# A change to a kernel

A Trainium2 kernel in Tile. Each change is traced through the code before it is run; then its result is given, and at the end why.

## The inputs

From the reference program:

~~~python
kernel_name = 'mk_adj_resnorm_d2_adj_512_8be6e3'
def setup_inputs(seed: int = 0):
    np.random.seed(seed)
    _w = jnp.asarray
    def _rec_inputs():
        import jax
        import jax.numpy as jnp
        _gk = jax.random.key(seed)
        x = -0.001547 + 1.001 * jax.random.normal(jax.random.fold_in(_gk, 1), (128, 128, 512), jnp.float32)
        _w = (1.0 + jnp.arange(128, dtype=jnp.float32)) ** -0.5
        _w = _w / _w.mean()
        _pij = jnp.clip(0.125 * _w[:, None] * _w[None, :], 0.0, 1.0)
        _a = jax.random.uniform(jax.random.fold_in(_gk, 2), (128, 128)) < _pij
        _a = jnp.logical_or(_a, jnp.swapaxes(_a, -1, -2))
        _a = jnp.logical_or(_a, jnp.eye(128, dtype=bool))
        _af = _a.astype(jnp.float32)
        _af = _af * jax.random.uniform(jax.random.fold_in(_gk, 3), (128, 128), jnp.float32, 0.05, 0.237401)
        adj = _af
        return x, adj
    x, adj = _rec_inputs()
    def _L0_gnn_setup():
        import jax, jax.numpy as jnp
        import numpy as np
        key = jax.random.key(seed)
        k1, k2, k3, k4 = jax.random.split(key, 4)
        B, D, N = (4, 128, 512)
        scale = 1.0 / np.sqrt(2 * D)
        x = jax.random.normal(k1, (B, D, N), dtype=jnp.float32)
        W1 = jax.random.normal(k2, (D, D), dtype=jnp.float32) * scale
        W2 = jax.random.normal(k3, (D, D), dtype=jnp.float32) * scale
        b = jax.random.normal(k4, (D,), dtype=jnp.float32) * scale
        return {'x': x, 'W1': W1, 'W2': W2, 'b': b}
    _L0_gnn_all = _L0_gnn_setup()
    _L0_gnn_in = {k: v for k, v in _L0_gnn_all.items() if k in ('b', )}
    del _L0_gnn_all
    def _L1_gnn_setup():
        import jax, jax.numpy as jnp
        import numpy as np
        B, N, D, H = (16, 1025, 512, 8)
        LN_EPS = 1e-05
        def _make_mask(key, n):
            n_proto = n - 1
            adj = jax.random.bernoulli(key, 0.03, (n_proto, n_proto)).astype(jnp.float32)
            adj = jnp.clip(adj + adj.T + jnp.eye(n_proto, dtype=jnp.float32), 0.0, 1.0)
            mask = jnp.zeros((n, n), dtype=jnp.float32)
            mask = mask.at[0, :].set(1.0).at[:, 0].set(1.0)
            mask = mask.at[1:, 1:].set(adj)
            return mask
        key = jax.random.key(seed)
        ks = jax.random.split(key, 7)
        s = 1.0 / np.sqrt(D)
        return {'x': jax.random.normal(ks[0], (B, N, D), dtype=jnp.float32), 'w_qkv': jax.random.uniform(ks[1], (D, 3 * D), dtype=jnp.float32, minval=-s, maxval=s), 'w_proj': jax.random.uniform(ks[2], (D, D), dtype=jnp.float32, minval=-s, maxval=s), 'b_proj': jnp.zeros((D,), dtype=jnp.float32), 'ln_gamma': jnp.ones((D,), dtype=jnp.float32), 'ln_beta': jnp.zeros((D,), dtype=jnp.float32), 'attn_mask': _make_mask(ks[3], N)}
    _L1_gnn_all = _L1_gnn_setup()
    _L1_gnn_in = {k: v for k, v in _L1_gnn_all.items() if k in ('w_qkv', 'w_proj', 'b_proj', 'ln_gamma', 'ln_beta', )}
    del _L1_gnn_all
    return {
        "x": x,
        "adj": adj,
        "L0_gnn_b": _L0_gnn_in["b"],
        "L1_gnn_w_qkv": _L1_gnn_in["w_qkv"],
        "L1_gnn_w_proj": _L1_gnn_in["w_proj"],
        "L1_gnn_b_proj": _L1_gnn_in["b_proj"],
        "L1_gnn_ln_gamma": _L1_gnn_in["ln_gamma"],
        "L1_gnn_ln_beta": _L1_gnn_in["ln_beta"],
    }
~~~

## The kernel

This version passes the check below. Parts that the changes do not touch are left out, as marked.

~~~python
from contextlib import ExitStack
import concourse.bass as bass
import concourse.tile as tile
from concourse import mybir
from concourse.bass import ds, ts
from concourse.masks import make_identity
from concourse._compat import with_exitstack
F32 = mybir.dt.float32
AF = mybir.ActivationFunctionType
ALU = mybir.AluOpType
AX = mybir.AxisListType
@with_exitstack
# ... lines 13 to 24 left out
):
    nc = tc.nc
    B, P, D = x.shape
    H = 8
    HD = D // H
    KC = D // P
    G = 4
    GT = G * P
    HT = GT // 2
    HE = D // 2
    NG = B // G
    NP = H // 2
    Q = 4
    QS = P // Q
    LA = 10
    EPS = 1e-5
    SCALE = HD ** -0.5
    const = ctx.enter_context(tc.tile_pool(name="const", bufs=1))
    sb = ctx.enter_context(tc.tile_pool(name="sb", bufs=1))
    small = ctx.enter_context(tc.tile_pool(name="small", bufs=4))
    dram = ctx.enter_context(tc.tile_pool(name="dram", bufs=3, space=bass.MemoryType.DRAM))
    psum = ctx.enter_context(tc.tile_pool(name="psum", bufs=1, space=bass.MemoryType.PSUM))
    pin = tc.keep_in_program_order
# ... lines 48 to 52 left out
    pin(nc.sync.dma_start(out=adj_sb, in_=adj))
    bias0 = const.tile([P, 1], F32, name="bias0")
    pin(nc.sync.dma_start(out=bias0, in_=l0_b.unsqueeze(1)))
    def broadcast(queue, name, src):
        t = const.tile([P, D], F32, name=name)
        pin(queue.dma_start(out=t, in_=src.partition_broadcast(P)))
        return t
    xs, pairs = {}, {}
    def load(q, *queues):
        tag, bufs = ("o", 3) if 2 <= q <= 4 else ("x", 2)
        pairs[q] = t = sb.tile([P, 2, D], F32, tag=tag, name=f"x_{q}", bufs=bufs)
        for j, queue in enumerate(queues):
            pin(queue.dma_start(out=t[:, j], in_=x[2 * q + j]))
        if not queues:
            pin(nc.sync.dma_start(out=t, in_=x[ds(2 * q, 2)].rearrange("j p d -> p j d")))
        for j in range(2):
            xs[2 * q + j] = t[:, j]
    def weight_load(w, src, col1, col2, cols, width):
        rows = src.rearrange("(d c p) e -> d p c e", d=2, p=P)
        for i, d, col in ((0, 0, col1), (3, 0, col2), (1, 1, col1), (2, 1, col2)):
            pin(
                nc.sync.dma_start(
                    out=w[:, i, :, ds(cols, width)], in_=rows[d, :, :, ds(col + cols, width)]
                )
            )
    def weight_sums(w, cols, width):
        t = w[:, :, :, ds(cols, width)]
        b11, b21, b22, b12 = (t[:, i] for i in range(4))
        tt(nc.gpsimd, t[:, 4], b12, b11, ALU.subtract)
        tt(nc.gpsimd, t[:, 6], b22, b12, ALU.subtract)
        tt(nc.gpsimd, t[:, 5], b22, t[:, 4], ALU.subtract)
        tt(nc.gpsimd, t[:, 3], b21, t[:, 5], ALU.subtract)
    WQK = [P, 7, 2, D]
    wqk = sb.tile(WQK, F32, tag="wqk", name="wqk")
    wv = const.tile([P, 7, 2, HE], F32, name="wv")
    wp = const.tile([P, 7, 2, HE], F32, name="wp")
# ... lines 89 to 91 left out
    weight_load(wqk, w_qkv, 0, D, 0, HE)
    load(2)
    weight_load(wqk, w_qkv, 0, D, HE, HE)
# ... lines 95 to 102 left out
    pt0 = psum.tile([P, P], F32, tag="po", name="pt0")
# ... lines 104 to 107 left out
    class Unit:
        def __init__(self, name, lefts, mm, out):
            self.name, self.lefts, self.mm, self.out = name, lefts, mm, out
            self.banks, self.snaps = {}, {}
        def product(self, i):
            bank, first = {1: (1, True), 6: (1, False), 7: (1, False), 2: (2, True),
                           5: (3, True), 3: (3, False), 4: (4, True)}[i]
            if first:
                self.banks[bank] = psum.tile(
                    [P, 2, HT], F32, tag=f"b{bank}", name=f"b{bank}_{self.name}"
                )
            self.mm(self.banks[bank], i - 1, self.lefts[i], first)
        def snap(self, k):
            t = sb.tile([P, 2, HT], F32, tag=f"u{k}", name=f"u{k}_{self.name}")
            pin(nc.scalar.copy(t, self.banks[1]))
            self.snaps[k] = t
        def result(self, half, col):
            bank, k = {(0, 0): (2, 1), (0, 1): (3, 2), (1, 0): (4, 3), (1, 1): (3, 3)}[half, col]
            pin(
                nc.vector.tensor_tensor(
# ... lines 128 to 137 stand in the diff
            (s[2], a11, a21, ALU.subtract),
            (s[3], a12, s[1], ALU.subtract),
        )
    def run_sums(sums, eng=None):
        for dst, a, b, op in sums:
            tt(eng or nc.gpsimd, dst, a, b, op)
    def weight_stationary(w, cols):
        def mm(bank, i, left, first):
            for k in range(2):
                for c in range(2):
# ... lines 148 to 166 stand in the diff
                        skip_group_check=True,
                    )
        return mm
    NC = 6
    stat_of = {}
    def bn(src, mv, k):
        st = small.tile([P, 6], F32, tag="st", name=f"st_{k}_{mv.name}")
        pin(nc.vector.bn_stats(st, src))
        pin(nc.vector.bn_aggr(mv[:, k], st))
    def finish_stats(mv, keys):
        n = len(keys)
        if n == 0:
            return
        sh = small.tile([P, NC], F32, tag="sh", name=f"sh_{mv.name}")
        pin(nc.vector.tensor_scalar(sh[:, :n], mv[:, :n, 0], -1.0, None, ALU.mult))
        rs = small.tile([P, NC], F32, tag="rs", name=f"rs_{mv.name}")
        pin(nc.gpsimd.tensor_scalar(rs[:, :n], mv[:, :n, 1], EPS, None, ALU.add))
        tt(nc.gpsimd, rs[:, :n], rs[:, :n], mhalf.to_broadcast([P, n]), ALU.pow)
        tt(nc.gpsimd, sh[:, :n], sh[:, :n], rs[:, :n], ALU.mult)
        for k, key in enumerate(keys):
            stat_of[key] = rs[:, k : k + 1], sh[:, k : k + 1]
# ... lines 188 to 194 stand in the diff
    def l0_max(f):
        amax = small.tile([P, 1], F32, tag="amax", name=f"amax_{f}")
        pin(nc.vector.tensor_reduce(amax, pas.pop(f), AX.X, ALU.max))
        rr[f] = small.tile([P, 1], F32, tag="r", name=f"r_{f}")
        pin(nc.vector.tensor_scalar(rr[f], amax, bias0, 0.0, ALU.add, ALU.max))
    def l0_add(f):
        pin(nc.scalar.activation(xs[f], xs[f], AF.Identity, bias=rr.pop(f)))
    def l0_norm(f):
# ... lines 203 to 209 stand in the diff
        for j in range(2):
            pin(
                nc.vector.transpose(
                    xts[q][:, :, :, j].rearrange("p q c b -> p c q b"),
                    xs[2 * q + j].rearrange("p (c q a) -> p c q a", c=KC, q=Q),
                )
            )
    def l0_transpose_pe(f):
        g, h, j = place(f)
        ps = psum.tile([P, KC, P], F32, tag=f"pss{j % 2}", name=f"pt_{f}")
# ... lines 220 to 236 stand in the diff
        t = pairs[q]
        tt(nc.gpsimd, t, t, be_bc.unsqueeze(1).to_broadcast([P, 2, D]), ALU.add)
    def l0_spill(q):
        spill[q] = dram.tile([P, 2, D], F32, tag="spill", name=f"spill_{q}", bufs=14)
# ... lines 241 to 249 stand in the diff
            qk[g, q, h] = sb.tile(
                [P, 2, 2, HT], F32, tag=f"qk{h}", name=f"qk_{g}_{q}_{h}", bufs=2 + h
# ... lines 252 to 262 stand in the diff
        g, j = divmod(b, G)
        return g, j // 2, j % 2
    def scores(b, banks=("pss0", "pss1")):
        g, h, jj = place(b)
        pss[b] = [
            psum.tile([P, NP, P], F32, tag=tag, name=f"pss{par}_{b}")
            for par, tag in enumerate(banks)
# ... lines 270 to 276 stand in the diff
        for par in range(2):
            pin(
                nc.vector.scalar_tensor_tensor(
                    s[:, par],
                    pss[b][par],
                    SCALE,
                    mask.unsqueeze(1).to_broadcast([P, NP, P]),
                    ALU.mult,
                    ALU.add,
# ... lines 286 to 289 left out
        nmax[b] = small.tile([P, H], F32, tag="nmax", name=f"nmax_{b}")
        pin(nc.vector.tensor_reduce(nmax[b], prob[b], AX.X, ALU.max, negate=True))
    def softmax_exp(b, heads=range(H)):
        if 0 in heads:
            psums[b] = small.tile([P, H], F32, tag="sums", name=f"sums_{b}")
# ... lines 295 to 304 left out
    def softmax_div(b):
        rec = small.tile([P, H], F32, tag="rec", name=f"rec_{b}")
        pin(nc.vector.reciprocal(rec, psums.pop(b)))
        p = prob[b]
        tt(nc.vector, p, p, rec.unsqueeze(2).to_broadcast([P, H, P]), ALU.mult)
    us, hops = {}, {}
    def prob_transpose(b):
        us[b] = u = sb.tile([P, Q, H, QS], F32, tag="pu", name=f"pu_{b}", bufs=2)
        pin(
            nc.vector.transpose(
                u.rearrange("p q h b -> p h q b"),
                prob.pop(b).rearrange("p h (q a) -> p h q a", q=Q),
            )
        )
    def prob_write(b):
        hops[b] = dram.tile([Q, QS, Q, H * QS], F32, tag="hop", name=f"hop_{b}")
        pin(
            nc.sync.dma_start(
                out=hops[b].rearrange("i a q f -> (i a) (q f)"),
                in_=us.pop(b).rearrange("p q h b -> p (q h b)"),
            )
        )
    def prob_read(b):
        hop = hops.pop(b)
        pT[b] = sb.tile([P, Q, H, QS], F32, tag="pT", name=f"pT_{b}", bufs=2)
        for q in range(Q):
            pin(
                nc.sync.dma_start(
                    out=pT[b][ds(q * QS, QS)].rearrange("a i h b -> a i (h b)"),
                    in_=hop[:, :, q].rearrange("i a f -> a i f"),
                )
            )
    def prob_move(b):
        prob_transpose(b)
        prob_write(b)
        prob_read(b)
    def attend(b, tag="po"):
        g, h, jj = place(b)
        v, t = vs[g, h], pT.pop(b)
        pos[b] = psum.tile([P, NP, P], F32, tag=tag, name=f"po_{b}")
        for pr in range(NP):
            for par in range(2):
                pe(
                    pos[b][ds(par * HD, HD), pr],
                    lhsT=v[:, jj, ds((2 * pr + par) * HD, HD)],
                    rhs=t[:, :, par * NP + pr],
                    start=True,
                    stop=True,
                )
    def attend_copy(b):
        g, h, jj = place(b)
        if jj == 0:
            oT[g, h] = sb.tile([P, KC, HT], F32, tag="oT", name=f"oT_{g}_{h}", bufs=2)
        pin(nc.scalar.copy(oT[g, h][:, :, ts(jj, P)], pos.pop(b)))
# ... lines 359 to 371 stand in the diff
        pin(nc.sync.dma_start(out=w, in_=w_proj.rearrange("(c p) e -> p c e", p=P)))
        return w, t[:, 2:].rearrange("p a b e -> p (a b) e")
    def add_bias(dst, cols):
        pe(dst, lhsT=ones, rhs=bp_bc[0:1, cols], start=False, stop=True, skip_group_check=True)
    def last_project(b, w, tag):
        g, h, jj = place(b)
        ps = psum.tile([P, D], F32, tag=tag, name=f"pp_{b}")
        for c in range(KC):
            pe(
                ps,
                lhsT=oT[g, h][:, c, ts(jj, P)],
# ... lines 383 to 387 left out
        add_bias(ps, slice(0, D))
        os_[b] = ps
    zs, xr = {}, {}
    def o_of(b):
        g, h, jj = place(b)
        return os_[b] if b in os_ else os_[g, h][:, jj]
    def tail_bias(q):
        g, h = divmod(q, 2)
        t = os_[g, h]
        tt(nc.gpsimd, t, t, bp_bc.unsqueeze(1).to_broadcast([P, 2, D]), ALU.add)
    def tail_reload(q):
        xr[q] = sb.tile([P, 2, D], F32, tag="xr", name=f"xr_{q}", bufs=2)
        pin(nc.sync.dma_start(out=xr[q], in_=spill.pop(q)))
        for j in range(2):
            rs_[2 * q + j] = xr[q][:, j]
    def tail_reload_one(b, place):
        rs_[b] = place
        pin(nc.sync.dma_start(out=place, in_=spill[b // 2][:, b % 2]))
    rs_, zp = {}, {}
    def tail_inner(q):
        zp[q] = sb.tile([P, 2, D], F32, tag="z", name=f"z_{q}")
        for j in range(2):
            b = 2 * q + j
            normalize(zp[q][:, j], o_of(b), ("o", b))
            zs[b] = rs_[b]
    def tail_residual(q):
        z, r, (g, h) = zp.pop(q), xr.pop(q), divmod(q, 2)
        rs_pair[q] = r
        tt(nc.gpsimd, z, z, ga_bc.unsqueeze(1).to_broadcast([P, 2, D]), ALU.mult)
        tt(nc.gpsimd, z, z, os_[g, h], ALU.add)
        tt(nc.gpsimd, r, r, z, ALU.add)
    def tail_outer(q):
        for b in (2 * q, 2 * q + 1):
            normalize(zs[b], zs[b], ("z", b))
    def tail_store(q):
        pair = rs_pair.pop(q)
        pin(nc.sync.dma_start(out=out[ds(2 * q, 2)].rearrange("j p d -> p j d"), in_=pair))
    rs_pair, ends = {}, {}
    class Rows:
        def __getitem__(self, b):
            return o_of(b)
# ... lines 429 to 435 stand in the diff
        if q not in ends:
            ends[q] = sb.tile([P, 2, D], F32, tag=tag, name=f"zl_{q}", bufs=bufs)
        zs[b] = ends[q][:, j]
    def tail_inner_one(b):
        z_tile(b)
        normalize(zs[b], o_of(b), ("o", b))
    def tail_residual_one(b):
        tt(nc.gpsimd, zs[b], zs[b], ga_bc, ALU.mult)
        tt(nc.gpsimd, zs[b], zs[b], o_of(b), ALU.add)
        tt(nc.gpsimd, zs[b], zs[b], rs_.pop(b), ALU.add)
    def tail_fused(b, mean):
        z_tile(b)
        z, o, (rs, _) = zs[b], o_of(b), stat_of.pop(("o", b))
        stt = nc.vector.scalar_tensor_tensor
        pin(stt(z, o, mean, ga_bc, ALU.subtract, ALU.mult))
        pin(stt(z, z, rs, o, ALU.mult, ALU.add))
        tt(nc.vector, z, z, rs_.pop(b), ALU.add)
    def tail_outer_one(b):
        z = zs.pop(b)
        normalize(z, z, ("z", b))
        pin(nc.sync.dma_start(out=out[b], in_=z))
    def stats(name, *items):
        mv = small.tile([P, NC, 2], F32, tag="mv", name=f"mv_{name}")
        for k, (kind, b) in enumerate(items):
            bn({"o": o_of, "z": zs.get, "y": xs.get}[kind](b), mv, k)
        finish_stats(mv, items)
        return mv
    for f, tag in enumerate(("pa", "po", "b3", "b4")):
        l0_mm(f, tag)
    mv = [small.tile([P, NC, 2], F32, tag="mv", name=f"mv_first_{k}") for k in range(2)]
    for f in range(G):
        l0_max(f)
        l0_add(f)
        if f > 0:
            bn(xs[f - 1], mv[(f - 1) // 2], (f - 1) % 2)
        if f == 2:
            finish_stats(mv[0], [("y", 0), ("y", 1)])
    bn(xs[3], mv[1], 1)
    finish_stats(mv[1], [("y", 2), ("y", 3)])
    weight_sums(wqk, 0, HE)
# ... lines 476 to 482 stand in the diff
    load(4)
# ... lines 484 to 489 stand in the diff
        l0_beta(q)
        l0_spill(q)
    cur.result(0, 0)
    cur.product(6)
    cur.snap(2)
    cur.product(5)
    for f, tag in zip(range(G, 2 * G), ("pa", "po", "pss0", "pss1")):
        l0_mm(f, tag)
    for f in range(G, 2 * G):
        l0_max(f)
        l0_add(f)
    cur.product(4)
    cur.product(7)
    stats("second", *(("y", f) for f in range(G, 2 * G)))
    before = cur
    cur = qk_unit(0, 1)
    load(5)
    weight_load(wp, w_proj, 0, HE, 0, HE)
    ga_bc = broadcast(nc.sync, "ga_bc", ln_gamma)
    bp_bc = broadcast(nc.sync, "bp_bc", b_proj)
    weight_sums(wv, 0, HE)
    before.snap(3)
    before.result(1, 1)
# ... lines 513 to 521 stand in the diff
    for f in range(G + 2, 2 * G):
        l0_norm(f)
    cur.product(6)
    cur.snap(2)
# ... lines 526 to 534 stand in the diff
        l0_add(f)
    for q in range(2, 4):
        l0_spill(q)
    cur.product(4)
    cur.product(7)
    stats("third", ("y", 8), ("y", 9))
# ... lines 541 to 547 stand in the diff
        n = p + 4 if p + 4 < B // 2 else None
        f = p + 5 if p + 5 < B // 2 else None
        ta, tb, to = tails(p)
        mv = small.tile([P, NC, 2], F32, tag="mv", name=f"mv_{p}")
        keys = []
        def one(kind, src, q):
            for t in (2 * q, 2 * q + 1):
                bn(src[t], mv, len(keys))
                keys.append((kind, t))
        if p > 0:
            attend(a - 2)
            before.snap(3)
            attend_copy(a - 2)
            attend(b - 2, "pa")
            attend_copy(b - 2)
            scores(a)
            scores(b, ("po", "pa"))
        else:
            before.snap(3)
        before.result(1, 1)
        if ph == 0 and p > 0:
            run_sums(xsums[2:3])
# ... lines 570 to 633 stand in the diff
            for j in range(2):
                l0_mm(2 * f + j, f"pss{j}")
        if to is not None:
# ... lines 637 to 668 stand in the diff
        second.result(0, 0)
        second.product(4)
# ... lines 671 to 676 stand in the diff
        if ph == 1 and g + 2 < NG:
            xsums = x_sums(g + 2)
# ... lines 679 to 849 stand in the diff
    for t in (L - 1, L - 7, L - 6, L):
        tail_outer_one(t)
_INS = [
    "x",
    "adj",
    "L0_gnn_b",
    "L1_gnn_w_qkv",
    "L1_gnn_w_proj",
    "L1_gnn_b_proj",
# ... lines 859 to 862 left out
def kernel(**inputs):
# ... lines 864 to 870 left out
    for name in _INS:
        a = _np.ascontiguousarray(inputs[name])
        arrays[f"in_{name}_dram"] = a
        args.append(
            nc.dram_tensor(
                f"in_{name}_dram", a.shape, _mybir.dt.from_np(a.dtype), kind="ExternalInput"
            ).ap()
        )
    for i, (shape, dtype) in enumerate(_OUTS):
        dt = _mybir.dt.from_np(_np.dtype(dtype))
        args.append(nc.dram_tensor(f"out_{i}_dram", shape, dt, kind="ExternalOutput").ap())
# ... lines 882 to 884 left out
    got = tuple(r.results[0][f"out_{i}_dram"] for i in range(len(_OUTS)))
    return got[0]
~~~

## The check

Each version is built for the chip and then run in the instruction-level simulator with its race detector on. The run must end, and the outputs must be finite and agree with the reference within bounds. A version can fail by a data race, a semaphore race, a deadlock, NaN or inf, wrong values, a read of memory that it has not written, or a refusal by the build. The simulator fills memory that was never written with NaN and refuses most reads of bytes that still belong to an earlier tile. Tile gives a tile its slot at its first write; tiles of one tag take their slots in the order in which the code first writes them, while other ready work may be reordered; a deadlock over slots is found when the kernel is built.

## Change 1, to the kernel above

~~~diff
--- before.py
+++ after.py
@@ -128,10 +128,8 @@
                     self.out[half, col], self.banks[bank], self.snaps[k], ALU.add
                 )
             )
-    def left_sums(name, a11, a12, a21, a22):
-        s = [
-            sb.tile([P, 2, HT], F32, tag=f"{name[0]}s{k}", name=f"s{k}_{name}") for k in range(1, 5)
-        ]
+    def left_sums(name, shape, a11, a12, a21, a22):
+        s = [sb.tile(shape, F32, tag=f"{name[0]}s{k}", name=f"s{k}_{name}") for k in range(1, 5)]
         return dict(zip((1, 2, 3, 4, 5, 6, 7), (a11, a12, s[3], a22, s[0], s[1], s[2]))), (
             (s[0], a21, a22, ALU.add),
             (s[1], s[0], a11, ALU.subtract),
@@ -148,19 +146,19 @@
                     pe(
                         bank[:, k],
                         lhsT=w[:, i, c, ds(cols + k * P, P)],
-                        rhs=left[:, c],
+                        rhs=left[:, :, c],
                         start=first and k == 0 and c == 0,
                         stop=True,
                         skip_group_check=True,
                     )
         return mm
-    def tokens_stationary(w):
+    def tokens_stationary(w, cut):
         def mm(bank, i, left, first):
             for k in range(2):
                 for c in range(2):
                     pe(
                         bank[:, k],
-                        lhsT=left[:, c, ts(k, P)],
+                        lhsT=cut(left, c, k),
                         rhs=w[:, i, c],
                         start=first and k == 0 and c == 0,
                         stop=True,
@@ -188,7 +186,7 @@
     def normalize(dst, src, key):
         rs, sh = stat_of.pop(key)
         pin(nc.scalar.activation(dst, src, AF.Identity, bias=sh, scale=rs))
-    pas, rr, xts, x1T, spill = {}, {}, {}, {}, {}
+    pas, rr, xts, xhops, x1T, spill = {}, {}, {}, {}, {}, {}
     def l0_mm(f, tag="pa"):
         pas[f] = psum.tile([P, D], F32, tag=tag, name=f"pa_{f}")
         pe(pas[f], lhsT=adjT, rhs=xs[f], start=True, stop=True)
@@ -203,7 +201,7 @@
         normalize(xs[f], xs[f], ("y", f))
     def x1T_tile(g):
         if g not in x1T:
-            x1T[g] = sb.tile([P, 2, KC, 2, Q, QS], F32, tag="x1T", name=f"x1T_{g}", bufs=2)
+            x1T[g] = sb.tile([P, 2, Q, KC, 2, QS], F32, tag="x1T", name=f"x1T_{g}", bufs=2)
         return x1T[g]
     def l0_transpose(q):
         xts[q] = sb.tile([P, Q, KC, 2, QS], F32, tag="xt", name=f"xt_{q}", bufs=2)
@@ -220,17 +218,27 @@
         for c in range(KC):
             pin(nc.tensor.transpose(ps[:, c], xs[f][:, ts(c, P)], ident))
         pin(
-            nc.vector.tensor_copy(x1T_tile(g)[:, h, :, j].rearrange("p c i b -> p c (i b)"), ps)
+            nc.vector.tensor_copy(
+                x1T_tile(g)[:, h, :, :, j].rearrange("p i c b -> p c i b"),
+                ps.rearrange("p c (i b) -> p c i b", i=Q),
+            )
         )
-    def l0_move(q, parts):
+    def l0_write(q):
+        xhops[q] = dram.tile([Q, QS, Q, KC * 2 * QS], F32, tag="xhop", name=f"xhop_{q}")
+        pin(
+            nc.sync.dma_start(
+                out=xhops[q].rearrange("i a q f -> (i a) (q f)"),
+                in_=xts.pop(q).rearrange("p q c j b -> p (q c j b)"),
+            )
+        )
+    def l0_read(q):
         g, h = divmod(q, 2)
-        t = x1T_tile(g)[:, h].rearrange("p c j i b -> p (c j) i b")
-        for k in parts:
-            i, r = divmod(k, Q)
+        hop = xhops.pop(q)
+        for r in range(Q):
             pin(
                 nc.sync.dma_start(
-                    out=t[ds(r * QS, QS), :, i],
-                    in_=xts[q][ds(i * QS, QS), r].rearrange("p c j b -> p (c j) b"),
+                    out=x1T_tile(g)[ds(r * QS, QS), h].rearrange("a i c j b -> a i (c j b)"),
+                    in_=hop[:, :, r].rearrange("i a f -> a i f"),
                 )
             )
     def l0_beta(q):
@@ -241,9 +249,9 @@
         pin(nc.sync.dma_start(out=spill[q], in_=pairs.pop(q)))
     x_lefts, qk, vs = {}, {}, {}
     def x_sums(g):
-        t = x1T[g].rearrange("p h c j i b -> p h c (j i b)")
-        blocks = [t[:, h, ds(2 * d, 2)] for h in range(2) for d in range(2)]
-        x_lefts[g], sums = left_sums(f"x_{g}", *blocks)
+        t = x1T[g].rearrange("p h i c j b -> p h i c (j b)")
+        blocks = [t[:, h, :, ds(2 * d, 2)] for h in range(2) for d in range(2)]
+        x_lefts[g], sums = left_sums(f"x_{g}", [P, Q, 2, 2 * QS], *blocks)
         return sums
     def qk_unit(g, q):
         for h in range(2):
@@ -252,11 +260,15 @@
             )
         out = {(h, c): qk[g, q, h][:, c] for h in range(2) for c in range(2)}
         return Unit(f"qk_{g}_{q}", x_lefts[g], weight_stationary(wqk, 2 * q * P), out)
+    def x_cut(left, c, k):
+        return left[:, :, c, ds(k * QS, QS)]
+    def o_cut(left, c, k):
+        return left[:, c, ts(k, P)]
     def v_unit(g):
         for h in range(2):
             vs[g, h] = sb.tile([P, 2, D], F32, tag="v", name=f"v_{g}_{h}", bufs=2)
         out = {(h, c): vs[g, h][:, :, ds(c * HE, HE)] for h in range(2) for c in range(2)}
-        return Unit(f"v_{g}", x_lefts.pop(g), tokens_stationary(wv), out)
+        return Unit(f"v_{g}", x_lefts.pop(g), tokens_stationary(wv, x_cut), out)
     pss, prob, psums, pT, pos, oT = {}, {}, {}, {}, {}, {}
     nmax = {}
     def place(b):
@@ -270,7 +282,8 @@
         ]
         for pr in range(NP):
             for par in range(2):
-                t = qk[g, pr // 2, h][ds(par * HD, HD), :, pr % 2, ts(jj, P)]
+                t = qk[g, pr // 2, h][ds(par * HD, HD), :, pr % 2]
+                t = t.rearrange("p s (i j b) -> p s i j b", i=Q, j=2)[:, :, :, jj]
                 pe(pss[b][par][:, pr], lhsT=t[:, 0], rhs=t[:, 1], start=True, stop=True)
     def softmax_max(b):
         s = sb.tile([P, 2, NP, P], F32, tag="s", name=f"s_{b}", bufs=2)
@@ -359,13 +372,14 @@
     o_lefts, os_ = {}, {}
     def o_sums(g):
         blocks = [oT[g, h][:, ds(2 * d, 2)] for h in range(2) for d in range(2)]
-        o_lefts[g], sums = left_sums(f"o_{g}", *blocks)
+        o_lefts[g], sums = left_sums(f"o_{g}", [P, 2, HT], *blocks)
         return sums
     def o_unit(g):
         for h in range(2):
-            os_[g, h] = sb.tile([P, 2, D], F32, tag="o", name=f"o_{g}_{h}", bufs=3)
+            tag, bufs = ("x", 2) if g == NG - 2 else ("o", 3)
+            os_[g, h] = sb.tile([P, 2, D], F32, tag=tag, name=f"o_{g}_{h}", bufs=bufs)
         out = {(h, c): os_[g, h][:, :, ds(c * HE, HE)] for h in range(2) for c in range(2)}
-        return Unit(f"o_{g}", o_lefts[g], tokens_stationary(wp), out)
+        return Unit(f"o_{g}", o_lefts[g], tokens_stationary(wp, o_cut), out)
     def last_load():
         t = sb.tile(WQK, F32, tag="wqk", name="wlast")
         w = t[:, :2].rearrange("p a b e -> p (a b) e")
@@ -429,7 +443,7 @@
     o_rows = Rows()
     def z_tile(b):
         q, j = divmod(b, 2)
-        tag, bufs = {58: ("x", 2), 59: ("x", 2), 60: ("z", 1), 61: ("xt", 2)}.get(q, ("xs", 1))
+        tag, bufs = {58: ("xt", 2), 59: ("xt", 2), 60: ("z", 1), 61: ("qk0", 2)}.get(q, ("xs", 1))
         if tag == "xs":
             zs[b] = sb.tile([P, D], F32, tag=f"xs{b - B + G + 1}", name=f"z_{b}")
             return
@@ -476,7 +490,7 @@
     weight_sums(wqk, HE, HE)
     for f in range(G):
         l0_norm(f)
-    for f in range(G):
+    for f in range(2):
         l0_transpose_pe(f)
     sums = x_sums(0)
     cur = qk_unit(0, 0)
@@ -484,6 +498,8 @@
     weight_load(wv, w_qkv, 2 * D, 2 * D + HE, 0, HE)
     cur.product(1)
     cur.snap(1)
+    for f in range(2, G):
+        l0_transpose_pe(f)
     cur.product(2)
     run_sums(sums, nc.vector)
     for q in range(2):
@@ -513,9 +529,9 @@
     before.result(1, 0)
     for f in range(G, G + 2):
         l0_norm(f)
+    cur.product(2)
     cur.product(1)
     cur.snap(1)
-    cur.product(2)
     cur.result(0, 0)
     before.product(3)
     before.result(0, 1)
@@ -526,9 +542,10 @@
     cur.product(5)
     for q in range(2, 4):
         l0_transpose(q)
+        l0_write(q)
+        l0_beta(q)
     for q in range(2, 4):
-        l0_beta(q)
-        l0_move(q, range(Q * Q))
+        l0_read(q)
     for f, tag in ((8, "pa"), (9, "po")):
         l0_mm(f, tag)
         l0_max(f)
@@ -541,7 +558,8 @@
     before = cur
     def tails(p):
         return [q if q >= 0 else None for q in (p - 3, p - 4, p - 5)]
-    for p in range(B // 2 - 3):
+    LAST = B // 2 - 4
+    for p in range(LAST + 1):
         g, ph = divmod(p, 2)
         a, b = 2 * p, 2 * p + 1
         first = v_unit(0) if p == 0 else qk_unit(g + 1, ph)
@@ -570,64 +588,68 @@
         if ph == 0 and ta is not None:
             tail_bias(ta)
         if ph == 0 and g > 0:
-            run_sums(o_sums(g - 1))
+            sums = o_sums(g - 1)
+            run_sums(sums[:3])
         if n is not None:
             for j in range(2):
                 l0_norm(2 * n + j)
         if tb is not None:
             tail_inner(tb)
-            tail_residual(tb)
         if p > 0:
             softmax_max(a)
         before.result(1, 0)
         if p > 0:
             softmax_max(b)
-        first.product(1)
-        first.snap(1)
-        first.product(2)
-        if p > 0:
+            first.product(1)
+            first.snap(1)
+            first.product(2)
             softmax_exp(a)
+        else:
+            first.product(2)
+            first.product(1)
+            first.snap(1)
         first.result(0, 0)
         before.product(3)
         before.result(0, 1)
+        if ph == 0 and p > 0:
+            run_sums(xsums[3:])
+        if ph == 0 and g > 0:
+            run_sums(sums[3:])
+        if tb is not None:
+            tail_residual(tb)
+        if n is not None:
+            l0_transpose(n)
+            l0_write(n)
+            l0_beta(n)
+        if ph == 1 and ta is not None:
+            tail_bias(ta)
+        first.product(6)
         if p == 0:
+            first.snap(2)
             scores(a)
             scores(b, ("po", "pa"))
             softmax_max(a)
             softmax_max(b)
             softmax_exp(a)
-        if ph == 0 and p > 0:
-            run_sums(xsums[3:])
-        if n is not None:
-            l0_transpose(n)
-            l0_move(n, range(8))
-            l0_beta(n)
-        if ph == 1 and ta is not None:
-            tail_bias(ta)
-        first.product(6)
-        softmax_exp(b, range(4))
-        first.snap(2)
-        softmax_exp(b, range(4, H))
+            softmax_exp(b)
+        else:
+            softmax_exp(b, range(4))
+            first.snap(2)
+            softmax_exp(b, range(4, H))
         first.product(5)
         first.product(4)
         first.product(7)
+        if n is not None:
+            l0_read(n)
         softmax_div(a)
-        prob_transpose(a)
-        prob_write(a)
-        if n is not None:
-            l0_move(n, range(8, 11))
-        prob_read(a)
+        prob_move(a)
         if ph == 1 and tb is not None:
             one("z", zs, tb)
         if ph == 0 and ta is not None:
             one("o", o_rows, ta)
         first.snap(3)
         softmax_div(b)
-        prob_transpose(b)
-        prob_write(b)
-        if n is not None:
-            l0_move(n, range(11, 14))
-        prob_read(b)
+        prob_move(b)
         first.result(1, 1)
         first.result(1, 0)
         if f is not None:
@@ -637,32 +659,32 @@
             tail_outer(to)
             tail_store(to)
         if n is not None:
-            l0_move(n, range(14, 16))
             l0_spill(n)
         if ta is not None:
             tail_reload(ta)
         if p + 6 < B // 2:
             load(p + 6)
         if p == 0:
-            weight_sums(wp, 0, HE)
             xsums = x_sums(1)
             run_sums(xsums[:3])
             second = qk_unit(1, 0)
+        elif p == LAST:
+            second = qk_unit(g + 1, 1)
         else:
             second = v_unit(g + 1) if ph else o_unit(g - 1)
-        second.product(1)
+        for i in (1, 2) if f is not None else (2, 1):
+            second.product(i)
         second.snap(1)
-        second.product(2)
         if f is not None:
             for j in range(2):
                 l0_max(2 * f + j)
                 l0_add(2 * f + j)
+        first.product(3)
+        first.result(0, 1)
         if ph == 0 and tb is not None:
             one("z", zs, tb)
         if ph == 1 and ta is not None:
             one("o", o_rows, ta)
-        first.product(3)
-        first.result(0, 1)
         second.product(6)
         second.snap(2)
         second.product(5)
@@ -671,6 +693,8 @@
         second.product(7)
         if p == 0:
             run_sums(xsums[3:])
+        if p == 1:
+            weight_sums(wp, 0, HE)
         if f is not None:
             one("y", xs, f)
         finish_stats(mv, keys)
@@ -679,171 +703,157 @@
             run_sums(xsums[:2])
         before = second
     L = B - 1
-    p = B // 2 - 3
-    a, b = 2 * p, 2 * p + 1
-    first = qk_unit(NG - 1, 1)
-    attend(a - 2)
+    po_pa = ("po", "pa")
+    def biased(unit, i):
+        unit.product(i)
+        bank, cols = {2: (2, slice(0, HE)), 5: (3, slice(HE, D)), 4: (4, slice(0, HE))}[i]
+        for k in range(2):
+            add_bias(unit.banks[bank][:, k], cols)
+    before, o_u, v_u = second, o_unit(NG - 3), v_unit(NG - 1)
+    attend(L - 7)
     before.snap(3)
-    attend_copy(a - 2)
-    attend(b - 2, "pa")
-    attend_copy(b - 2)
-    scores(a)
-    scores(b, ("po", "pa"))
+    attend_copy(L - 7)
+    attend(L - 6, "pa")
+    attend_copy(L - 6)
+    scores(L - 5)
+    scores(L - 4, po_pa)
     before.result(1, 1)
-    tail_inner(p - 4)
-    tail_residual(p - 4)
-    softmax_max(a)
+    tail_inner(B // 2 - 7)
+    softmax_max(L - 5)
     before.result(1, 0)
-    softmax_max(b)
-    first.product(1)
-    first.snap(1)
-    first.product(2)
-    softmax_exp(a)
-    first.result(0, 0)
+    softmax_max(L - 4)
+    o_u.product(1)
+    o_u.snap(1)
+    biased(o_u, 2)
+    softmax_exp(L - 5)
+    o_u.result(0, 0)
     before.product(3)
     before.result(0, 1)
-    first.product(6)
-    softmax_exp(b, range(4))
-    first.snap(2)
-    softmax_exp(b, range(4, H))
-    first.product(5)
-    first.product(4)
-    first.product(7)
-    for q in (p - 3, p - 2):
-        tail_bias(q)
-    softmax_div(a)
-    prob_move(a)
-    mv = small.tile([P, NC, 2], F32, tag="mv", name="mv_last")
-    bn(zs[2 * p - 8], mv, 0)
-    bn(zs[2 * p - 7], mv, 1)
-    first.snap(3)
-    softmax_div(b)
-    prob_move(b)
-    first.result(1, 1)
-    first.result(1, 0)
-    tail_outer(p - 5)
-    tail_store(p - 5)
-    tail_reload(p - 3)
-    second = v_unit(NG - 1)
-    second.product(1)
-    second.snap(1)
-    second.product(2)
-    for k in range(4):
-        bn(o_of(2 * p - 6 + k), mv, 2 + k)
-    finish_stats(mv, [("z", 2 * p - 8), ("z", 2 * p - 7)] + [("o", 2 * p - 6 + k) for k in range(4)])
-    first.product(3)
-    first.result(0, 1)
+    tail_residual(B // 2 - 7)
+    o_u.product(6)
     scores(L - 3)
+    softmax_exp(L - 4, range(4))
+    o_u.snap(2)
+    softmax_exp(L - 4, range(4, H))
+    softmax_div(L - 5)
+    prob_move(L - 5)
+    biased(o_u, 5)
     softmax_max(L - 3)
-    second.product(6)
-    second.snap(2)
-    second.product(5)
-    softmax_exp(L - 3)
-    second.result(0, 0)
-    second.product(4)
-    second.product(7)
+    scores(L - 2, po_pa)
+    biased(o_u, 4)
+    o_u.product(7)
+    softmax_exp(L - 3, range(4))
+    o_u.snap(3)
+    softmax_exp(L - 3, range(4, H))
+    softmax_div(L - 4)
+    prob_move(L - 4)
+    softmax_max(L - 2)
+    o_u.result(1, 1)
+    o_u.result(1, 0)
+    tail_reload(B // 2 - 6)
     wlast, room = last_load()
-    for t in (L - 9, L - 8):
+    for t in range(L - 9, L + 1):
         tail_reload_one(t, room[:, t - L + 9])
-    before = second
+    v_u.product(2)
+    v_u.product(1)
+    v_u.snap(1)
+    o_u.product(3)
+    softmax_exp(L - 2, range(4))
+    o_u.result(0, 1)
+    v_u.result(0, 0)
+    v_u.product(6)
+    v_u.snap(2)
+    softmax_exp(L - 2, range(4, H))
+    v_u.product(5)
+    v_u.product(4)
+    v_u.product(7)
+    softmax_div(L - 3)
+    prob_transpose(L - 3)
+    prob_write(L - 3)
+    stats(
+        "last_1",
+        ("z", L - 13), ("z", L - 12), ("o", L - 11), ("o", L - 10), ("o", L - 9), ("o", L - 8),
+    )
     attend(L - 5)
-    before.snap(3)
+    v_u.snap(3)
     attend_copy(L - 5)
     attend(L - 4, "pa")
     attend_copy(L - 4)
-    sums = o_sums(NG - 2)
-    cur = o_unit(NG - 2)
-    scores(L - 2)
-    before.result(1, 1)
-    run_sums(sums)
-    tail_outer(p - 4)
-    for t in (L - 11, L - 10):
+    prob_read(L - 3)
+    scores(L - 1)
+    v_u.result(1, 1)
+    for t in range(L - 11, L - 7):
         tail_inner_one(t)
-        tail_residual_one(t)
-    softmax_max(L - 2)
-    before.result(1, 0)
-    cur.product(1)
-    cur.snap(1)
-    cur.product(2)
-    for k in range(2):
-        add_bias(cur.banks[2][:, k], slice(0, HE))
-    before.product(3)
-    for t in (L - 9, L - 8):
-        tail_inner_one(t)
-    softmax_div(L - 3)
-    prob_move(L - 3)
-    softmax_exp(L - 2)
-    tail_store(p - 4)
-    for t in range(L - 7, L + 1):
-        tail_reload_one(t, room[:, t - L + 9])
-    cur.result(0, 0)
-    before.result(0, 1)
-    scores(L - 1)
-    cur.product(4)
-    for k in range(2):
-        add_bias(cur.banks[4][:, k], slice(0, HE))
-    cur.product(6)
-    cur.snap(2)
-    cur.product(5)
-    for k in range(2):
-        add_bias(cur.banks[3][:, k], slice(HE, D))
-    cur.product(7)
-    for t in (L - 9, L - 8):
-        tail_residual_one(t)
+    tail_residual_one(L - 11)
+    softmax_max(L - 1)
+    scores(L, po_pa)
+    v_u.result(1, 0)
+    run_sums(o_sums(NG - 2))
+    o_u = o_unit(NG - 2)
+    o_u.product(1)
+    o_u.snap(1)
+    biased(o_u, 2)
     softmax_div(L - 2)
     prob_move(L - 2)
-    softmax_max(L - 1)
+    softmax_exp(L - 1)
+    softmax_max(L)
+    o_u.result(0, 0)
+    v_u.product(3)
+    v_u.result(0, 1)
+    for t in range(L - 10, L - 7):
+        tail_residual_one(t)
+    o_u.product(6)
+    softmax_exp(L, range(4))
+    o_u.snap(2)
+    softmax_exp(L, range(4, H))
+    biased(o_u, 5)
+    biased(o_u, 4)
+    o_u.product(7)
+    softmax_div(L - 1)
+    prob_move(L - 1)
     attend(L - 3)
+    o_u.snap(3)
     attend_copy(L - 3)
-    last_project(L - 3, wlast, "b2")
-    scores(L)
-    mv = small.tile([P, NC, 2], F32, tag="mv", name="mv_last_1")
-    bn(zs[L - 11], mv, 0)
-    softmax_max(L)
-    softmax_exp(L - 1)
-    bn(zs[L - 10], mv, 1)
-    finish_stats(mv, [("z", L - 11), ("z", L - 10)])
-    cur.snap(3)
     attend(L - 2, "pa")
     attend_copy(L - 2)
-    last_project(L - 2, wlast, "b1")
-    softmax_exp(L)
-    softmax_div(L - 1)
-    prob_move(L - 1)
-    cur.result(1, 1)
-    cur.result(1, 0)
-    cur.product(3)
-    stats("last_2", ("o", L - 5), ("o", L - 4))
-    for t in (L - 11, L - 10):
-        tail_outer_one(t)
+    tail_outer(B // 2 - 7)
+    tail_store(B // 2 - 7)
+    o_u.result(1, 1)
+    softmax_div(L)
+    prob_move(L)
+    o_u.result(1, 0)
+    o_u.product(3)
+    o_u.result(0, 1)
+    stats("last_2", ("o", L - 5), ("o", L - 4), ("z", L - 11), ("z", L - 10))
+    last_project(L - 3, wlast, "b2")
+    last_project(L - 2, wlast, "pss0")
     for t in (L - 5, L - 4):
         tail_inner_one(t)
         tail_residual_one(t)
-    softmax_div(L)
-    prob_move(L)
-    cur.result(0, 1)
     attend(L - 1)
     attend_copy(L - 1)
-    last_project(L - 1, wlast, "b4")
-    mv3 = stats("last_3", ("o", L - 3), ("o", L - 2), ("o", L - 7), ("o", L - 6))
-    stats("last_4", ("z", L - 9), ("z", L - 8))
+    for t in (L - 11, L - 10):
+        tail_outer_one(t)
+    last_project(L - 1, wlast, "pss1")
+    stats("last_3", ("z", L - 9), ("z", L - 8), ("o", L - 7), ("o", L - 6))
+    mv = stats("last_4", ("o", L - 3), ("o", L - 2))
     for t in (L - 7, L - 6):
         tail_inner_one(t)
         tail_residual_one(t)
+    attend(L, "pa")
+    attend_copy(L)
+    last_project(L, wlast, "b1")
     for t in (L - 9, L - 8):
         tail_outer_one(t)
-    tail_fused(L - 3, mv3[:, 0, 0:1])
-    tail_fused(L - 2, mv3[:, 1, 0:1])
-    attend(L, "pa")
-    attend_copy(L)
-    last_project(L, wlast, "b3")
-    mv5 = stats("last_5", ("o", L - 1), ("z", L - 3), ("z", L - 2))
-    mv6 = stats("last_6", ("o", L), ("z", L - 5), ("z", L - 4))
-    tail_fused(L - 1, mv5[:, 0, 0:1])
+    tail_fused(L - 3, mv[:, 0, 0:1])
+    tail_fused(L - 2, mv[:, 1, 0:1])
+    mv = stats("last_5", ("o", L - 1), ("z", L - 5), ("z", L - 4))
+    mv2 = stats("last_6", ("o", L), ("z", L - 3), ("z", L - 2))
+    tail_fused(L - 1, mv[:, 0, 0:1])
+    for t in (L - 5, L - 4):
+        tail_outer_one(t)
+    tail_fused(L, mv2[:, 0, 0:1])
     for t in (L - 3, L - 2):
-        tail_outer_one(t)
-    tail_fused(L, mv6[:, 0, 0:1])
-    for t in (L - 5, L - 4):
         tail_outer_one(t)
     stats("last_7", ("z", L - 1), ("z", L - 7), ("z", L - 6))
     stats("last_8", ("z", L))
~~~

### Trace

**Step 1. The diff, hunk by hunk.**
- `left_sums` takes a `shape`; tags `xs1..4` and `os1..4` stay.
- `weight_stationary` reads `left[:, :, c]`; `tokens_stationary` reads `cut(left, c, k)`.
- `x1T` becomes `[P, 2, Q, KC, 2, QS]`. `l0_transpose_pe` writes that layout. `l0_move` becomes `l0_write` and `l0_read` through the DRAM tag `xhop`.
- `x_sums`, `x_cut` and `scores` take new indices; `o_cut` is the old index.
- `o_unit(NG-2)` goes to tag `x`; `z_tile` 58, 59 go to `xt` and 61 to `qk0`.
- Prologue: transposes of f=2,3 come after `product(1)`.
- Loop: `product(2)` sometimes precedes `product(1)`; gpsimd sums and residuals move; `weight_sums(wp)` moves to p==1; at `p == LAST`, `second` is `qk_unit(g + 1, 1)`.
- Epilogue rewritten: `o_unit(NG - 3)` and `v_unit(NG - 1)` now run there, before `o_unit(NG-2)`.

**Step 2. The hop through DRAM.** B=128, P=128, Q=4, QS=32, KC=4. The vector transpose puts feature c·128+q·32+a of token i·32+b at `xts[i*32+a, q, c, j, b]`. `l0_write` lays this down as `(i a) (q f)` with f=(c j b) of 256 elements. `l0_read` with r puts `hop[:, :, r]`, as a,i,f, at partitions r·32+a, `[h, i, (c j b)]`. This is the feature row that is wanted, and both sides are [32,4,256]. The destination's partition comes from dim 0 alone, as the Trainium skill's DMA page requires. Tile orders the read after the write, because both touch one dram tile.

**Step 3. Left operands and scores.** The view `[P,2,4,4,64]` gives blocks `[P,4,2,64]`, equal to the sums' shape. `left[:, :, c]` is [P,4,64], which is 256 columns and matches `bank[:, k]` with HT=256. The columns are ordered (i j b), and `scores` splits them the same way and picks `jj`, giving [64,4,32], 128 columns in token order. `x_cut` with k=j gives [P,4,32], also token order. `o_cut` is the old index. Values agree.

**Step 4. PE transposes in the prologue.** `product(1)` reads a11, h=0, which f=0,1 wrote. Does anything read h=1 before f=2,3? `run_sums(sums, nc.vector)` stands after them, and `product(2)` reads a12, still h=0. The copy's views are both [P,4,4,32].

**Step 5. Product order.** `product(2)` opens bank 2 and `product(1)` opens bank 1; each carries its own `start`. `product(6)` and `product(7)` add to bank 1 after its opening, and `product(3)` adds to bank 3 after 5. Swapping 1 and 2 leaves every group intact.

**Step 6. Delayed sums.** `sums[3:]` writes s[3], read only by `product(3)`. For `o_unit(g-1)` that comes in the next trip. `x_sums` s[3] is written before `first.product(3)`. `wp` is summed at the end of p=1 and first read by `o_unit(0)` at p=2.

**Step 7. Last trip of the loop.** LAST = 64-4 = 60, so g=30, ph=0, a=120, b=121.
- `attend_copy(a - 2)` is block 118, place (29,1,0), which first writes `oT[29,1]`. Block 116 at p=59 first wrote `oT[29,0]`.
- `sums = o_sums(29)` sets `o_lefts[29]`. `left_sums` puts a11, a12, a22 directly under keys 1, 2, 4, so products 1 and 2 read `oT[29,0]` itself and product 4 reads `oT[29,1]`.
- Previously `second` at p=60 was `o_unit(29)`, whose products 1, 2 and 4 ran in this trip. Now it is `qk_unit(31, 1)`. Nothing in trip 60 performs those reads.

**Step 8. oT slots in the epilogue.** `oT` has `bufs=2`; after trip 60 both slots hold `oT[29,0]` and `oT[29,1]`. L=127. The first lines are `attend(L - 7)`, `before.snap(3)`, `attend_copy(L - 7)`. Block 120 is divmod(120,4) = (30,0), so h=0, jj=0, and the `if jj == 0` branch makes `oT[30, 0]`. Its first write needs a slot, so it needs `oT[29,0]` released. Can that happen first? The release waits for `o_u.product(1)` and `biased(o_u, 2)`, which come later in the code.

A regular trip gives the contrast. At p=59, copy 116 needs `oT[28,0]`, whose readers in `o_unit(28)` all ran in trip 58, and `product(3)` reads only s[3]. That trip has no such wait.

**Step 9. Does the PE reach those products?** PE code order is: attend 120 into `po`, attend 121 into `pa`, scores 122 into `pss0`/`pss1`, `scores(L - 4, po_pa)`, then `before` has no PE work until `o_u.product(1)`. The scores of 123 open new tiles of tags `po` and `pa`. PSUM tags have one slot (`bufs=1`), so `po` must be released by `attend_copy(L - 7)`. The circle is:
- copy 120 waits for the slot of `oT[29,0]`;
- that waits for `o_u.product(1)` and product 2 on the PE;
- those stand behind `scores(L - 4, po_pa)` on the PE;
- that waits for `po`, released by copy 120.

`pa` is caught too, since copy 121 writes the same `oT[30,0]`. The definition of `pe` is left out; the transposes and nearly every other instruction use `pin`, that is `keep_in_program_order`. With the matmuls kept in order the circle has no exit. ScalarE is pinned as well: `o_u.snap(1)` stands behind the stuck copy.

**Step 10. Remaining places.**
- Tag `o`: residual 56 runs at p=60 and residual 57 in the epilogue before `o_u.result(1, 1)`, so g=29's slots come free.
- Tag `x`: pair 63 is spilled at p=59, so g=30's outputs find slots.
- `xt`, `qk0` and `z` tiles are each 4 KiB, equal to their slots.
- The `room` view has ten D-wide rows, indices 0 to 9, for t=118..127, which is in bounds.
- `spill` entries 59 to 63 remain, as only 58 is popped.

**Step 11. Weighing.** Layout, product order and operand shapes hold. The one fault is the slot cycle of steps 8 and 9: moving `o_unit(29)` behind the first write of `oT[30,0]` while `po` is wanted in between. It depends on no timing, only on the matmuls' program order, and Tile finds slot cycles when the kernel is built, before any value is computed. The forecast is a deadlock.

Verdict before the run: it deadlocks (chance of passing: 7 in 100).

### Result

The version was refused by the build.

~~~text
AssertionError: matmul: the stationary operand (lhsT) lowers to [[2048, 128], [256, 4], [1, 32]], which must be a [K, M] pattern with exactly one free dimension (got 3 dims including the partition dim); slice or rearrange lhsT so its free dims merge (the compiler back end: "RHS AP can only have one free dimension")
  line 608, in kernel_body: first.product(2)
  line 119, in product: self.mm(self.banks[bank], i - 1, self.lefts[i], first)
  line 159, in mm: pe(
  line 49, in pe: pin(nc.tensor.matmul(*args, **kwargs))
~~~

## Trying a fix

At p = 0, `first.product(2)` of `v_unit(0)` passes `x_cut` as `lhsT`. `x1T` now stores (i c j b): token block i steps 256, b steps 1, partition row 2048. The lowered pattern has two free dims, [256, 4] and [1, 32], where one is allowed. `scores` repeats the slip with steps 64 and 1. The new layout line set it off. The repair needs 128 adjacent tokens, so the hop must interleave i before reading; restoring (c j i b) also mends `scores`. Keeping the DRAM hop avoids returning to `l0_move`. Two further faults stand in the epilogue. Steps 8 and 9 give a slot circle, cured by issuing products 1 and 2 before copy 120. Trip 60 runs outer pair 55 and the epilogue only 57, so pair 56 is never normalized or stored.

~~~diff
--- before.py
+++ after.py
@@ -147,5 +147,5 @@
                         bank[:, k],
                         lhsT=w[:, i, c, ds(cols + k * P, P)],
-                        rhs=left[:, :, c],
+                        rhs=left[:, c],
                         start=first and k == 0 and c == 0,
                         stop=True,
@@ -202,5 +202,5 @@
     def x1T_tile(g):
         if g not in x1T:
-            x1T[g] = sb.tile([P, 2, Q, KC, 2, QS], F32, tag="x1T", name=f"x1T_{g}", bufs=2)
+            x1T[g] = sb.tile([P, 2, KC, 2, Q, QS], F32, tag="x1T", name=f"x1T_{g}", bufs=2)
         return x1T[g]
     def l0_transpose(q):
@@ -219,17 +219,16 @@
             pin(nc.tensor.transpose(ps[:, c], xs[f][:, ts(c, P)], ident))
         pin(
-            nc.vector.tensor_copy(
-                x1T_tile(g)[:, h, :, :, j].rearrange("p i c b -> p c i b"),
-                ps.rearrange("p c (i b) -> p c i b", i=Q),
-            )
+            nc.vector.tensor_copy(x1T_tile(g)[:, h, :, j].rearrange("p c i b -> p c (i b)"), ps)
         )
     def l0_write(q):
-        xhops[q] = dram.tile([Q, QS, Q, KC * 2 * QS], F32, tag="xhop", name=f"xhop_{q}")
-        pin(
-            nc.sync.dma_start(
-                out=xhops[q].rearrange("i a q f -> (i a) (q f)"),
-                in_=xts.pop(q).rearrange("p q c j b -> p (q c j b)"),
-            )
-        )
+        xhops[q] = dram.tile([QS, Q * KC * 2, Q, QS], F32, tag="xhop", name=f"xhop_{q}")
+        t = xts.pop(q)
+        for i in range(Q):
+            pin(
+                nc.sync.dma_start(
+                    out=xhops[q][:, :, i],
+                    in_=t[ds(i * QS, QS)].rearrange("p q c j b -> p (q c j) b"),
+                )
+            )
     def l0_read(q):
         g, h = divmod(q, 2)
@@ -238,6 +237,6 @@
             pin(
                 nc.sync.dma_start(
-                    out=x1T_tile(g)[ds(r * QS, QS), h].rearrange("a i c j b -> a i (c j b)"),
-                    in_=hop[:, :, r].rearrange("i a f -> a i f"),
+                    out=x1T_tile(g)[ds(r * QS, QS), h].rearrange("a c j i b -> a (c j i b)"),
+                    in_=hop[:, ds(r * KC * 2, KC * 2)].rearrange("a f i b -> a (f i b)"),
                 )
             )
@@ -250,7 +249,7 @@
     x_lefts, qk, vs = {}, {}, {}
     def x_sums(g):
-        t = x1T[g].rearrange("p h i c j b -> p h i c (j b)")
-        blocks = [t[:, h, :, ds(2 * d, 2)] for h in range(2) for d in range(2)]
-        x_lefts[g], sums = left_sums(f"x_{g}", [P, Q, 2, 2 * QS], *blocks)
+        t = x1T[g].rearrange("p h c j i b -> p h c (j i b)")
+        blocks = [t[:, h, ds(2 * d, 2)] for h in range(2) for d in range(2)]
+        x_lefts[g], sums = left_sums(f"x_{g}", [P, 2, HT], *blocks)
         return sums
     def qk_unit(g, q):
@@ -262,5 +261,5 @@
         return Unit(f"qk_{g}_{q}", x_lefts[g], weight_stationary(wqk, 2 * q * P), out)
     def x_cut(left, c, k):
-        return left[:, :, c, ds(k * QS, QS)]
+        return left[:, c, ts(k, P)]
     def o_cut(left, c, k):
         return left[:, c, ts(k, P)]
@@ -283,6 +282,5 @@
         for pr in range(NP):
             for par in range(2):
-                t = qk[g, pr // 2, h][ds(par * HD, HD), :, pr % 2]
-                t = t.rearrange("p s (i j b) -> p s i j b", i=Q, j=2)[:, :, :, jj]
+                t = qk[g, pr // 2, h][ds(par * HD, HD), :, pr % 2, ts(jj, P)]
                 pe(pss[b][par][:, pr], lhsT=t[:, 0], rhs=t[:, 1], start=True, stop=True)
     def softmax_max(b):
@@ -713,4 +711,6 @@
     attend(L - 7)
     before.snap(3)
+    o_u.product(1)
+    biased(o_u, 2)
     attend_copy(L - 7)
     attend(L - 6, "pa")
@@ -723,7 +723,5 @@
     before.result(1, 0)
     softmax_max(L - 4)
-    o_u.product(1)
     o_u.snap(1)
-    biased(o_u, 2)
     softmax_exp(L - 5)
     o_u.result(0, 0)
@@ -751,4 +749,6 @@
     o_u.result(1, 1)
     o_u.result(1, 0)
+    tail_outer(B // 2 - 8)
+    tail_store(B // 2 - 8)
     tail_reload(B // 2 - 6)
     wlast, room = last_load()
~~~

Both stationary operands become 128 adjacent columns. The hop writes four [32, 32, 32] pieces and reads four [32, 1024] pieces, with counts equal on both sides. Products 1 and 2 need only banks already freed by `before.snap(3)` and `result(0, 0)`, so `oT[29, 0]` is released in time. Pair 56 leaves before `xr` is reused. No tile grows. The remaining risk is another slot circle in the rewritten epilogue, or a left-out line that disagrees; passing is more likely than not. Chance of passing: 73 in 100.

The patched version passed the check.

The run confirms that all edits together build and pass; the patched version was not run on a chip. No run tested the slot or pair 56 hunks alone. The patch cures the operand fault, giving up the token-block-first x1T layout and the single DMA of `l0_write`. "The repair needs 128 adjacent tokens" is too strong: one free dimension with a constant step suffices. Likewise "the hop must interleave i before reading" names one way, since a read per token block could place the tokens. "Products 1 and 2 need only banks already freed" omits their operands, which earlier code writes: `oT[29, 0]`, blocks 0 and 1 of `wp`, which `weight_load` fills, and the `ones` and `bp_bc` rows that `add_bias` reads. Neither product reads a block that `weight_sums` writes.

## Why change 1 failed

The rule comes from the message: after lowering, the stationary operand may have one free dimension. Two dimensions of more than one element each merge only where the outer step equals the inner step times the inner count. A block of 32 tokens with unit step would need an outer step of 32; the new layout puts the feature chunks and the image index between the blocks.

Before the change, i and b stood together at the end of the row, so `ts(k, P)` and `ts(jj, P)` each cut one run. `qk_unit` carried the tokens in `rhs`, which was not refused with several free dimensions.

On a chip. The build refuses this version, so no program exists and nothing reaches a chip.

The trace in hindsight. Step 3 failed. It formed `x_cut`'s shape, "[P,4,32], also token order", and closed on "Values agree", checking values but not whether that shape is legal as `lhsT`. Step 11 repeated "operand shapes hold" and wrongly called the slot cycle "the one fault". The same step 3 passed `t[:, 0]` in `scores`, which has the same slip.

The cycle of steps 7 to 9 was never reported by a run, since the build stopped earlier. The patched version does not have it, as products 1 and 2 of `o_u` now precede `attend_copy(L - 7)`; its pass agrees with the finding but does not prove it.

Step 10 missed another fault. Trip 60 has `to` = 55, and the epilogue then calls only `tail_outer(B // 2 - 7)`, which is 57. Pair 56 never gets its outer normalization and is never stored, so rows 112 and 113 of the output are left out. The patched version adds `tail_outer(B // 2 - 8)` and its store; no run showed this fault alone.

To carry over. When a change reorders the dimensions of a tile that feeds a matmul as `lhsT`, write out the steps and counts of each slice and check that its free dimensions merge into one; equal values and shapes do not show this. When an epilogue is rewritten, list the pair numbers that each stage handles.
